# Split-precision float32r down projection in the layer-1 expert loop, with its operand buffers placed in the space of the summary rows

A Trainium2 kernel in raw Bass, reviewed for correctness before it was run.

## The reference

~~~python
import numpy as np
import jax
import jax.numpy as jnp
def _softmax(x, axis=-1):
    return jax.nn.softmax(x, axis=axis)
def _gelu(x):
    return jax.nn.gelu(x, approximate=True)
def _silu(x):
    return jax.nn.silu(x)
def _sigmoid(x):
    return jax.nn.sigmoid(x)
def _layernorm(x, axis=-1, eps=1e-05):
    m = jnp.mean(x, axis=axis, keepdims=True)
    v = jnp.var(x, axis=axis, keepdims=True)
    return (x - m) / jnp.sqrt(v + eps)
def _scatter_add(tgt, idx, src, axis=0):
    return tgt.at[idx].add(src)
def _segment_sum(src, seg, n):
    return jax.ops.segment_sum(src, seg, n)
kernel_name = 'mk_flamingo_gated_d2_seqx_r4_99f862'
def setup_inputs(seed: int=0):
    np.random.seed(seed)
    _w = jnp.asarray
    def _rec_inputs():
        import jax
        import jax.numpy as jnp
        _rk = jax.random.key(seed)
        x = -0.0002928 + 1 * jax.random.normal(jax.random.fold_in(_rk, 1), (4, 512, 512), jnp.float32)
        _lenS = 512 - jax.random.randint(jax.random.fold_in(_rk, 7), (4,), 0, max(1, 512 // 4) + 1, jnp.int32)
        _lenS2 = 512 - jax.random.randint(jax.random.fold_in(_rk, 8), (4,), 0, max(1, 512 // 4) + 1, jnp.int32)
        _ctx_2048P = jax.random.normal(jax.random.fold_in(_rk, 11), (4, 16, 512), jnp.float32)
        _ctx_2048c = jax.random.dirichlet(jax.random.fold_in(_rk, 511), 0.3 * jnp.ones((16,), jnp.float32), (4, 512))
        _ctx_2048t = jnp.einsum('bsk,bkd->bsd', _ctx_2048c, _ctx_2048P)
        _ctx_2048t = _ctx_2048t * jax.lax.rsqrt(jnp.mean(jnp.square(_ctx_2048t)) + 1e-12) * 0.953939
        ctx_2048 = -1.39393e-06 + 0.999914 * (_ctx_2048t + 0.3 * jax.random.normal(jax.random.fold_in(_rk, 611), (4, 512, 512), jnp.float32))
        _g = jax.random.normal(jax.random.fold_in(_rk, 9001), (2, 2), jnp.float32)
        _g = jnp.sign(_g) * jnp.maximum(jnp.abs(_g), 1.0) + (_g == 0) * 1.0
        g_xattn = _g[0]
        g_ffn = _g[1]
        return (x, ctx_2048, g_xattn, g_ffn)
    x, ctx_2048, g_xattn, g_ffn = _rec_inputs()
    def _L0_xattn_setup():
        import jax, jax.numpy as jnp
        import numpy as np
        import math
        N_HEADS = 8
        key = jax.random.key(seed)
        k1, k2, k3 = jax.random.split(key, 3)
        N, W, T, S = (4, 128, 512, 512)
        q = jax.random.normal(k1, (N, W, T), dtype=jnp.float32)
        k = jax.random.normal(k2, (N, W, S), dtype=jnp.float32)
        v = jax.random.normal(k3, (N, W, S), dtype=jnp.float32)
        return {'q': q, 'k': k, 'v': v}
    _L0_xattn_all = _L0_xattn_setup()
    _L0_xattn_in = {k: v for k, v in _L0_xattn_all.items() if k in ()}
    del _L0_xattn_all
    def _L0_ffn_setup():
        import jax, jax.numpy as jnp
        import numpy as np
        B, S, D = (4, 512, 512)
        E, K, M = (8, 2, 256)
        key = jax.random.key(seed)
        k0, k1, k2, k3, k4 = jax.random.split(key, 5)
        d_scale = D ** (-0.5)
        m_scale = M ** (-0.5)
        return {'x': jax.random.normal(k0, (B, S, D), jnp.float32), 'w_gate': jax.random.normal(k1, (D, E), jnp.float32) * d_scale, 'wi_0': jax.random.normal(k2, (E, D, M), jnp.float32) * d_scale, 'wi_1': jax.random.normal(k3, (E, D, M), jnp.float32) * d_scale, 'wo': jax.random.normal(k4, (E, M, D), jnp.float32) * m_scale}
    _L0_ffn_all = _L0_ffn_setup()
    _L0_ffn_in = {k: v for k, v in _L0_ffn_all.items() if k in ('w_gate', 'wi_0', 'wi_1', 'wo')}
    del _L0_ffn_all
    def _L1_xattn_setup():
        import jax, jax.numpy as jnp
        import numpy as np
        from jax import lax
        LN_EPS = 1e-05
        key = jax.random.key(seed)
        ks = jax.random.split(key, 8)
        B, S, T, D = (4, 128, 512, 512)
        scale = 0.02
        return {'Z': jax.random.normal(ks[0], (B, S, D), dtype=jnp.float32), 'kv': jax.random.normal(ks[1], (B, T, D), dtype=jnp.float32), 'decay': jnp.float32(0.9), 'W_in': jax.random.normal(ks[2], (D, D), dtype=jnp.float32) * scale, 'b_in': jnp.zeros((D,), dtype=jnp.float32), 'W_out': jax.random.normal(ks[3], (D, D), dtype=jnp.float32) * scale, 'b_out': jnp.zeros((D,), dtype=jnp.float32), 'gamma': jnp.ones((D,), dtype=jnp.float32), 'beta': jnp.zeros((D,), dtype=jnp.float32)}
    _L1_xattn_all = _L1_xattn_setup()
    _L1_xattn_in = {k: v for k, v in _L1_xattn_all.items() if k in ('decay', 'W_in', 'b_in', 'W_out', 'b_out', 'gamma', 'beta')}
    del _L1_xattn_all
    def _L1_ffn_setup():
        import jax, jax.numpy as jnp
        import numpy as np
        B, T, D = (2, 256, 512)
        E, K, H = (64, 4, 128)
        S, HS = (2, H * K)
        CAP = 128
        key = jax.random.key(seed)
        ks = jax.random.split(key, 9)
        scale = 0.02
        return {'x': jax.random.normal(ks[0], (B, T, D), jnp.float32), 'Wr': jax.random.normal(ks[1], (D, E), jnp.float32) * scale, 'router_bias': jnp.zeros((E,), jnp.float32), 'Wg': jax.random.normal(ks[2], (E, D, H), jnp.float32) * scale, 'Wu': jax.random.normal(ks[3], (E, D, H), jnp.float32) * scale, 'Wd': jax.random.normal(ks[4], (E, H, D), jnp.float32) * scale, 'Sg': jax.random.normal(ks[5], (S, D, HS), jnp.float32) * scale, 'Su': jax.random.normal(ks[6], (S, D, HS), jnp.float32) * scale, 'Sd': jax.random.normal(ks[7], (S, HS, D), jnp.float32) * scale}
    _L1_ffn_all = _L1_ffn_setup()
    _L1_ffn_in = {k: v for k, v in _L1_ffn_all.items() if k in ('Wr', 'router_bias', 'Wg', 'Wu', 'Wd', 'Sg', 'Su', 'Sd')}
    del _L1_ffn_all
    return {'x': x, 'ctx_2048': ctx_2048, 'g_xattn': g_xattn, 'g_ffn': g_ffn, 'L0_ffn_w_gate': _L0_ffn_in['w_gate'], 'L0_ffn_wi_0': _L0_ffn_in['wi_0'], 'L0_ffn_wi_1': _L0_ffn_in['wi_1'], 'L0_ffn_wo': _L0_ffn_in['wo'], 'L1_xattn_decay': _L1_xattn_in['decay'], 'L1_xattn_W_in': _L1_xattn_in['W_in'], 'L1_xattn_b_in': _L1_xattn_in['b_in'], 'L1_xattn_W_out': _L1_xattn_in['W_out'], 'L1_xattn_b_out': _L1_xattn_in['b_out'], 'L1_xattn_gamma': _L1_xattn_in['gamma'], 'L1_xattn_beta': _L1_xattn_in['beta'], 'L1_ffn_Wr': _L1_ffn_in['Wr'], 'L1_ffn_router_bias': _L1_ffn_in['router_bias'], 'L1_ffn_Wg': _L1_ffn_in['Wg'], 'L1_ffn_Wu': _L1_ffn_in['Wu'], 'L1_ffn_Wd': _L1_ffn_in['Wd'], 'L1_ffn_Sg': _L1_ffn_in['Sg'], 'L1_ffn_Su': _L1_ffn_in['Su'], 'L1_ffn_Sd': _L1_ffn_in['Sd']}
def reference(x, ctx_2048, g_xattn, g_ffn, L0_ffn_w_gate, L0_ffn_wi_0, L0_ffn_wi_1, L0_ffn_wo, L1_xattn_decay, L1_xattn_W_in, L1_xattn_b_in, L1_xattn_W_out, L1_xattn_b_out, L1_xattn_gamma, L1_xattn_beta, L1_ffn_Wr, L1_ffn_router_bias, L1_ffn_Wg, L1_ffn_Wu, L1_ffn_Wd, L1_ffn_Sg, L1_ffn_Su, L1_ffn_Sd):
    import jax
    import jax.numpy as jnp
    def _L0_xattn_ref(q, k, v):
        import jax, jax.numpy as jnp
        import numpy as np
        import math
        N_HEADS = 8
        bs, width, T = q.shape
        S = k.shape[-1]
        ch = width // N_HEADS
        qh = q.reshape(bs * N_HEADS, ch, T)
        kh = k.reshape(bs * N_HEADS, ch, S)
        vh = v.reshape(bs * N_HEADS, ch, S)
        scale = 1.0 / math.sqrt(ch)
        attn = jnp.einsum('bct,bcs->bts', qh * scale, kh * scale)
        attn = jax.nn.softmax(attn, axis=-1)
        out = jnp.einsum('bts,bcs->bct', attn, vh)
        return out.reshape(bs, width, T)
    def _L0_ffn_ref(x, w_gate, wi_0, wi_1, wo):
        import jax, jax.numpy as jnp
        import numpy as np
        B, S, D = (4, 512, 512)
        E, K, M = (8, 2, 256)
        b, s, d = x.shape
        e = w_gate.shape[1]
        xf = x.reshape(-1, d)
        logits = jnp.dot(xf, w_gate)
        top_logits, top_idx = jax.lax.top_k(logits, K)
        weights = jax.nn.softmax(top_logits, axis=-1)
        flat_idx = top_idx.reshape(-1)
        sort_order = jnp.argsort(flat_idx)
        token_ids = sort_order // K
        sorted_x = jnp.take(xf, token_ids, axis=0)
        group_sizes = jnp.bincount(flat_idx, length=E).astype(jnp.int32)
        h0 = jax.lax.ragged_dot(sorted_x, wi_0, group_sizes)
        h1 = jax.lax.ragged_dot(sorted_x, wi_1, group_sizes)
        inter = jax.nn.silu(h0) * h1
        out_sorted = jax.lax.ragged_dot(inter, wo, group_sizes)
        unsort = jnp.argsort(sort_order)
        out = jnp.take(out_sorted, unsort, axis=0).reshape(-1, K, d)
        out = jnp.einsum('tkd,tk->td', out, weights)
        return out.reshape(b, s, d)
    def _L1_xattn_ref(Z, kv, decay, W_in, b_in, W_out, b_out, gamma, beta):
        import jax, jax.numpy as jnp
        import numpy as np
        from jax import lax
        LN_EPS = 1e-05
        B, T, D = kv.shape
        K = jax.nn.sigmoid(decay)
        x = jnp.einsum('btd,ed->bte', kv, W_in) + b_in
        def scan_fn(s, xt):
            s = K * s + xt
            return (s, s)
        s0 = jnp.zeros((B, D), dtype=kv.dtype)
        _, states = lax.scan(scan_fn, s0, jnp.swapaxes(x, 0, 1))
        states = jnp.swapaxes(states, 0, 1)
        proj = jnp.einsum('btd,ed->bte', states, W_out) + b_out
        summary = jnp.mean(proj, axis=1, keepdims=True)
        y = Z + summary
        mu = jnp.mean(y, axis=-1, keepdims=True)
        var = jnp.mean((y - mu) ** 2, axis=-1, keepdims=True)
        return (y - mu) / jnp.sqrt(var + LN_EPS) * gamma + beta
    def _L1_ffn_ref(x, Wr, router_bias, Wg, Wu, Wd, Sg, Su, Sd):
        import jax, jax.numpy as jnp
        import numpy as np
        B, T, D = (2, 256, 512)
        E, K, H = (64, 4, 128)
        S, HS = (2, H * K)
        CAP = 128
        Bx, Tx, Dx = x.shape
        N = Bx * Tx
        flat = x.reshape(N, Dx)
        logits = flat @ Wr + router_bias
        scores = jax.nn.softmax(logits, axis=-1)
        topk_scores, topk_idx = jax.lax.top_k(scores, K)
        topk_scores = topk_scores / topk_scores.sum(-1, keepdims=True)
        eid = topk_idx.reshape(-1)
        w = topk_scores.reshape(-1)
        tok = jnp.repeat(jnp.arange(N), K)
        oh = jax.nn.one_hot(eid, E, dtype=jnp.int32)
        pos = (jnp.cumsum(oh, axis=0) * oh).sum(-1) - 1
        valid = pos < CAP
        xb = jnp.zeros((E, CAP, Dx), x.dtype).at[eid, pos].set(flat[tok], mode='drop')
        h = jax.nn.silu(jnp.einsum('ecd,edh->ech', xb, Wg)) * jnp.einsum('ecd,edh->ech', xb, Wu)
        yb = jnp.einsum('ech,ehd->ecd', h, Wd)
        y = yb[eid, jnp.minimum(pos, CAP - 1)] * (w * valid)[:, None]
        out = jnp.zeros((N, Dx), x.dtype).at[tok].add(y)
        hs = jax.nn.silu(jnp.einsum('nd,sdh->nsh', flat, Sg)) * jnp.einsum('nd,sdh->nsh', flat, Su)
        out = out + jnp.einsum('nsh,shd->nd', hs, Sd)
        return out.reshape(Bx, Tx, Dx)
    x = x + jnp.tanh(g_xattn[0]) * _L0_xattn_ref(_layernorm(x, axis=-1), ctx_2048, ctx_2048)
    x = x + jnp.tanh(g_ffn[0]) * _L0_ffn_ref(_layernorm(x, axis=-1), L0_ffn_w_gate, L0_ffn_wi_0, L0_ffn_wi_1, L0_ffn_wo)
    x = x + jnp.tanh(g_xattn[1]) * _L1_xattn_ref(_layernorm(x, axis=-1), ctx_2048, L1_xattn_decay, L1_xattn_W_in, L1_xattn_b_in, L1_xattn_W_out, L1_xattn_b_out, L1_xattn_gamma, L1_xattn_beta)
    x = x + jnp.tanh(g_ffn[1]) * _L1_ffn_ref(_layernorm(x, axis=-1), L1_ffn_Wr, L1_ffn_router_bias, L1_ffn_Wg, L1_ffn_Wu, L1_ffn_Wd, L1_ffn_Sg, L1_ffn_Su, L1_ffn_Sd)
    return x
_drawn_inputs = setup_inputs
def setup_inputs(seed=0):
    import zlib
    import numpy as np
    out = dict(_drawn_inputs(seed))
    spreads = {'g_ffn': (-1.0, 0.6),
     'L1_xattn_b_in': (0.0, 0.1),
     'L1_xattn_b_out': (0.0, 0.1),
     'L1_xattn_gamma': (1.0, 0.2),
     'L1_xattn_beta': (0.0, 0.1),
     'L1_ffn_router_bias': (0.0, 0.714)}
    factors = {'L1_ffn_Wr': 3.794, 'L1_ffn_Wg': 3.732, 'L1_ffn_Wu': 3.674, 'L1_ffn_Wd': 3.62}
    for name, (base, spread) in spreads.items():
        noise = np.random.default_rng([zlib.crc32(name.encode()), seed]).standard_normal(out[name].shape)
        drawn = base * np.exp(spread * noise) if base else spread * noise
        out[name] = jnp.asarray(drawn.astype(out[name].dtype))
    for name, factor in factors.items():
        out[name] = (out[name] * factor).astype(out[name].dtype)
    return out
~~~

## The kernel before

This version passed the check below.

Parts that the change does not touch are left out, as marked.

~~~python
from contextlib import ExitStack
import concourse.bass as bass
from concourse import mybir
F32 = mybir.dt.float32
F32R = mybir.dt.float32r
BF16 = mybir.dt.bfloat16
I32 = mybir.dt.int32
U32 = mybir.dt.uint32
ALU = mybir.AluOpType
ACT = mybir.ActivationFunctionType
AX = mybir.AxisListType
P = 128
B, SEQ, D = 4, 512, 512
TILES = B * SEQ // P
TPB = SEQ // P
DB = D // P
HEAD = 64
E0, M0 = 8, 256
E1, H1, TOP1, CAP1 = 64, 128, 4, 128
NSH, HSH = 2, 512
LN_EPS = 1e-5
E0_STRIDE = B * SEQ + P
L0_TILES = 40
DUMMY_ROW = E0 * E0_STRIDE
TAB0_ROWS = DUMMY_ROW + E0 * P
ZERO_CHUNKS = 2 * E0
W_RING = 12
W_EARLY = 9
X_RING = 8
X_EARLY = 4
XW = D + 16
NO_TOKEN = 1 << 20
SUMS = 2
def need(eng, sem, value, alone=0):
    if not isinstance(value, int):
        if alone:
            eng.wait_ge(sem, alone)
        eng.wait_ge(sem, value)
    elif value > 0:
        eng.wait_ge(sem, value)
def row(t, k):
    if isinstance(k, int):
        return t[:, k, :]
    return t[:, bass.ds(k, 1), :].rearrange("p o d -> p (o d)")
def valid(*tiles, n=TILES):
    return all(not isinstance(k, int) or 0 <= k < n for k in tiles)
def steps(eng, step, n, ring, lead, tail):
    first, last = max(-(-lead // ring), -(-4 // ring)), (n - lead) // ring
    for i in range(-lead, first * ring):
        step(i, i // ring, i % ring)
    with eng.Fori(first, last) as u:
        for c in range(ring):
            step(u * ring + c, u, c)
    for i in range(last * ring, n + tail):
        step(i, i // ring, i % ring)
def build(nc, A, out):
    ctx = ExitStack()
    with ctx:
        def sb(name, shape, dt=F32, c=ctx, side=None):
            return c.enter_context(nc.sbuf_tensor(name, shape, dt, side=side))
        bank = [ctx.enter_context(nc.psum_tensor(f"bank{n}", [P, 512], F32)) for n in range(8)]
        x_sb = sb("x_sb", [P, TILES, D])
        ident = sb("ident", [P, P])
        identb = sb("identb", [P, P], BF16)
        onesb = sb("onesb", [P, P], BF16)
        before = sb("before", [P, P], BF16)
        iota_e = sb("iota_e", [P, E1])
        base0 = sb("base0", [P, E0])
        base1 = sb("base1", [P, E1])
        rowid = sb("rowid", [P, 1])
        gates = sb("gates", [P, 4])
        top0 = sb("top0", [P, TILES, 2])
        slot0 = sb("slot0", [P, TILES, 2], I32)
        take0 = sb("take0", [P, TILES, 2], I32)
        summary = sb("summary", [P, B, D])
        mstate = sb("mstate", [P, DB, B])
        tinfo = sb("tinfo", [1, L0_TILES, 2], I32)
        bin_col = sb("bin_col", [P, DB])
        tab0 = nc.dram_tensor("tab0", (TAB0_ROWS, D), F32, kind="Internal").ap()
        ytab0 = nc.dram_tensor("ytab0", (L0_TILES * P, D), F32, kind="Internal").ap()
        tab1 = nc.dram_tensor("tab1", (E1 * CAP1, XW), F32, kind="Internal").ap()
        sums1 = nc.dram_tensor("sums1", (B * SEQ, D), F32, kind="Internal").ap()
        out_rows = out.rearrange("b t d -> (b t) d")
        out_begun = ctx.enter_context(nc.semaphore("out_begun"))
        arena0 = ExitStack()
        later = ExitStack()
        with arena0:
            w01 = sb("w01", [P, E0 * DB, 2 * M0], F32, arena0, "right")
            wo0 = sb("wo0", [P, E0 * (M0 // P), D], F32, arena0, "right")
            s_w0 = arena0.enter_context(nc.semaphore("weights0_loaded"))
            s_padded = ctx.enter_context(nc.semaphore("table0_padded"))
            s_padded_too = ctx.enter_context(nc.semaphore("table0_padded_too"))
            s_zero1 = ctx.enter_context(nc.semaphore("table1_zeroed"))
            s_win = ctx.enter_context(nc.semaphore("w_in_loaded"))
            scattered0 = [ctx.enter_context(nc.semaphore(f"scattered_{n}")) for n in ("even", "odd")]
            T = dict(locals())
            held = ExitStack()
            with held:
                T["zeros"] = sb("zeros", [P, XW], F32, held)
                T["chosen"] = sb("chosen", [P, 2, E0], BF16, held)
                T["ccol"] = sb("ccol", [P, 2, TPB], F32, held)
                T["ucol"] = sb("ucol", [P, DB, B], F32, held)
                T["ones"] = sb("ones", [P, E0], F32, held)
                T["win"], T["wout"] = (sb(n, [P, DB, D], F32, held) for n in ("win", "wout"))
                attention(nc, A, T)
            later.__enter__()
            T["s_ws"] = later.enter_context(nc.semaphore("shared_weights_loaded"))
            staged = ExitStack()
            staged.__enter__()
            T["stage_all"] = sb("stage_up", [P, NSH * DB * HSH + TPB * (XW - D)], F32, staged)
            T["stage_up"] = T["stage_all"][:, 0:NSH * DB * HSH].rearrange("p (s w) -> p s w", s=NSH)
            mixture0(nc, A, T)
        with later:
            with staged:
                T["stage_gate"] = sb("stage_gate", [P, NSH, DB * HSH], F32, staged)
                T["y0"] = sb("y0", [P, TPB, 2, D], F32, staged)
                T["hidden"] = T["stage_gate"][:].rearrange("p s (n t) -> p (s n) t", t=SEQ)
                T["s_w1"] = [staged.enter_context(nc.semaphore(f"m1_loaded_{n}")) for n in range(W_RING)]
                T["w_sd"] = sb("w_sd", [P, NSH, DB, HSH], F32, later, "right")
                T["flat_hi"], T["flat_lo"] = (sb(n, [P, DB, SEQ], F32R, later, "right") for n in ("flat_hi", "flat_lo"))
                splits = ExitStack()
                T["w_hi"], T["w_lo"] = (sb(n, [P, NSH, 2, DB * HSH], F32R, splits, "right") for n in ("w_hi", "w_lo"))
                def ring():
                    splits.close()
                    T["w1"] = sb("m1_w", [P, W_RING - 3, 3, D], F32, later, "right")
                T["ring"] = ring
                middle(nc, A, T)
                experts(nc, A, T)
def attention(nc, A, T):
    c = ExitStack()
    with c:
        def sb(name, shape, dt=F32):
            return c.enter_context(nc.sbuf_tensor(name, shape, dt))
        def sem(name):
            return c.enter_context(nc.semaphore(name))
# ... lines 136 to 186 left out
        k_hi, k_lo, q_parts = (parts.enter_context(nc.sbuf_tensor(n, [P, 2, 2, D], F32R)) for n in ("k_hi", "k_lo", "q_parts"))
# ... lines 188 to 211 left out
        NA = 3
        SMALL = 16 * 4
# ... lines 214 to 234 left out
        def _(sp):
# ... lines 236 to 254 left out
            def behind(u):
# ... lines 256 to 260 left out
                for n in range(2):
                    chunk = t1[u * 2 + n] if isinstance(u, int) else \
                        t1[bass.ds(u * 2 + n, 1)].rearrange("o p r d -> p (o r) d")
                    sp.dma_start(chunk, zeros[:].unsqueeze(1).broadcast_to(
                        [P, E1 * CAP1 // (ZERO_CHUNKS * P), XW])).then_inc(s_zero1, 16)
                chunk = sums[u] if isinstance(u, int) else sums[bass.ds(u, 1)].rearrange("o p r d -> p (o r) d")
                sp.dma_start(chunk, zeros[:, 0:D].unsqueeze(1).broadcast_to(
# ... lines 268 to 282 left out
            sp.dma_start(bin_col[:], A["L1_xattn_b_in"].rearrange("(b p) -> p b", p=P),
                         allow_slow_non_contiguous=True).then_inc(s_bias, 16)
            sp.wait_ge(k_lo_ready, TILES)
            load_context(0)
# ... lines 287 to 372 left out
        def _(pe):
# ... lines 374 to 379 left out
            pe.wait_ge(col_ready, 1)
            nc.tensor.matmul(pM[:, 0:TPB], flip, ccol[:, 0, :], start=True, stop=True).then_inc(col_full, 1)
            pe.wait_ge(wsel_ready, 1)
            def weighted_context(tiles):
# ... lines 384 to 390 left out
            def counts():
                nc.tensor.matmul(pS[0][:, 0:E0], onesb[:], mask[:, (TILES - 1) % 2, :], start=True, stop=False)
                nc.tensor.matmul(pS[0][:, 0:E0], onesb[:], chosen[:, (TILES - 1) % 2, :], start=False,
                                 stop=True).then_inc(cnt_full, 1)
            def weights_sum():
                for j in range(TPB):
# ... lines 397 to 425 left out
            def rough(k, s, m):
                h, t = m // 4, m % 4
                need(pe, pm_read, k * 8 + m)
                nc.tensor.matmul(pM[:], q_parts[:, s, h, t * P:t * P + P], k_hi[:, s, h, :],
                                 start=True, stop=True).then_inc(pm_full, 1)
            def step(i, u, odd):
                s, o = odd, 1 - odd
# ... lines 433 to 435 left out
                for b in range(4):
                    if valid(i):
                        scores(i, s, b)
                    if b == 0 and valid(i - 3):
                        need(pe, mask_ready, i - 2)
                        nc.tensor.matmul(pT[:, 0:E0], before[:], mask[:, o, :], start=True, stop=False)
                        nc.tensor.matmul(pT[:, 0:E0], onesb[:], chosen[:, o, :], start=False,
                                         stop=True).then_inc(pos_full, 1)
                        if isinstance(i, int) and i == TILES + 1:
                            weights_sum()
# ... lines 446 to 489 left out
        def _(act):
# ... lines 491 to 493 left out
            def step(i, u, odd):
                s, o = odd, 1 - odd
                for b in range(4):
# ... lines 497 to 503 left out
                    if b == 0 and valid(i - 1):
                        need(act, x1_ready, i - 1)
                        need(act, p_used, i * 8)
                        nc.scalar.copy(attn[0:HEAD, :], pO[o * 2][HEAD:P, :])
                        nc.scalar.copy(attn[HEAD:P, :], pO[o * 2 + 1][0:HEAD, :]).then_inc(sums_ready, 1)
                    if b == 1 and valid(i - 1):
                        for h in range(2):
# ... lines 511 to 513 left out
                    if b == 0 and valid(i - 2):
                        need(act, xnT_full, i - 1)
                        nc.scalar.copy(xnT[:].rearrange("p d t -> p (d t)"), pT[:]).then_inc(xnT_ready, 1)
                    if b == 3 and valid(i + 2):
                        need(act, qk_done, i + 1)
# ... lines 519 to 535 left out
            act.wait_ge(ctx_summed, 1)
            nc.scalar.copy(urow[:], pM[0:B, :]).then_inc(urow_ready, 1)
            act.wait_ge(uT_full, 1)
            nc.scalar.copy(ucol[:].rearrange("p n b -> p (n b)"), pM[:, 0:DB * B])
        @block.vector
        def _(dve):
# ... lines 542 to 559 left out
            def rough_max(k, s, m):
# ... lines 561 to 563 left out
                nc.vector.tensor_reduce(negmax[:, s, m:m + 1], pM[:], AX.X, ALU.max,
                                        negate=True).then_inc(pm_read, 1)
            def largest(k):
                need(dve, lg_full, k + 1)
# ... lines 568 to 692 left out
def mixture0(nc, A, T):
    c = ExitStack()
    with c:
        def sb(name, shape, dt=F32):
            return c.enter_context(nc.sbuf_tensor(name, shape, dt))
        def sem(name):
            return c.enter_context(nc.semaphore(name))
        bank, ident, tinfo, w01, wo0 = T["bank"], T["ident"], T["tinfo"], T["w01"], T["wo0"]
        N, MB = L0_TILES, M0 // P
        RING = 4
        AHEAD = RING - 1
        HALF = DB // 2
# ... lines 705 to 757 left out
        def _(pool):
            def step(i, u, q):
                e = expert(pool, tinfo, i)
                for m in range(MB):
                    need(pool, dn_hi_ready, i * MB + (m + 1))
                    nc.gpsimd.tensor_tensor(dn_lo[:, m, :], row(wo0, e * MB + m), dn_hi[:, m, :],
                                            ALU.subtract).then_inc(dn_lo_ready, 1)
            steps(pool, step, N, RING, 0, 0)
        @block.tensor
        def _(pe):
            def step(i, u, q):
# ... lines 769 to 795 left out
                if valid(i - 1, n=N):
                    need(pe, inT_ready, i)
                    need(pe, y_ready, i - 2)
                    for m in range(MB):
                        need(pe, dn_lo_ready, (i - 1) * MB + (m + 1))
                        for part, (h, w) in enumerate(((in_hi, dn_hi), (in_lo, dn_hi), (in_hi, dn_lo))):
                            last = nc.tensor.matmul(pY[o][:], h[:, o, m, :], w[:, m, :], start=(m == 0 and part == 0),
                                                    stop=(m == MB - 1 and part == 2))
                        last.then_inc(y_full if m == MB - 1 else dn_used, 1)
                if isinstance(i, int) and i == -1:
                    pe.wait_ge(mrow_ready, 1)
# ... lines 807 to 815 left out
        def _(act):
            act.wait_ge(T["s_w0"], 16 * 3 * E0)
            def first_half(i):
                need(act, half_used, i)
                e = expert(act, tinfo, i)
                nc.scalar.copy(up_hi[:, 0:HALF, :], blocks(w01, e * DB, HALF)).then_inc(up_hi_ready, 1)
                return e
            def second_half(e):
                nc.scalar.copy(up_hi[:, HALF:DB, :], blocks(w01, e * DB + HALF, HALF)).then_inc(up_hi_ready, 1)
            second_half(first_half(0))
            nc.scalar.activation(act_g[0:1, 0:1], ident[0:1, 0:1], ACT.Silu)
            def step(i, u, q):
                s, o = q % 2, 1 - q % 2
                if valid(i + 1, n=N):
                    need(act, xT_full, i + 2)
                    need(act, h_full, i)
                    nc.scalar.copy(x_hi[:, o].rearrange("p d t -> p (d t)"), pX[o][:]).then_inc(x_hi_ready, 1)
                    e = first_half(i + 1) if valid(i, n=N) else None
                if valid(i, n=N):
                    need(act, h_full, i + 1)
                    need(act, in_ready, i)
                    nc.scalar.activation(act_g[:], pH[s][:, 0:M0], ACT.Silu).then_inc(g_ready, 1)
                if valid(i + 1, n=N) and valid(i, n=N):
                    second_half(e)
                if valid(i, n=N):
                    e = expert(act, tinfo, i)
                    for m in range(MB):
                        need(act, y_full if m == MB - 1 else dn_used, i)
                        nc.scalar.copy(dn_hi[:, m, :], row(wo0, e * MB + m)).then_inc(dn_hi_ready, 1)
                if valid(i - 1, n=N):
                    need(act, y_full, i)
                    need(act, stored[o], (u * (RING // 2) + (q - 1) // 2) * 16)
                    nc.scalar.copy(y[:, o, :], pY[o][:]).then_inc(y_ready, 1)
            steps(act, step, N, RING, 1, 1)
        @block.vector
        def _(dve):
            def split_up(i, e, half):
                at = slice(half * HALF, half * HALF + HALF)
                need(dve, up_hi_ready, 2 * i + (half + 1))
                nc.vector.tensor_tensor(up_lo[:, at, :], blocks(w01, e * DB + half * HALF, HALF), up_hi[:, at, :],
                                        ALU.subtract).then_inc(up_lo_ready, 1)
            def step(i, u, q):
                s, o = q % 2, 1 - q % 2
                if valid(i - 1, n=N):
# ... lines 860 to 864 left out
                    nc.vector.tensor_tensor(in_lo[:, o].rearrange("p m t -> p (m t)"), pI[o][:, 0:M0], hi,
                                            ALU.subtract).then_inc(inT_ready, 1)
                if valid(i + 1, n=N):
                    need(dve, x_hi_ready, i + 2)
                    nc.vector.tensor_tensor(x_lo[:, o].rearrange("p d t -> p (d t)"), pX[o][:],
                                            x_hi[:, o].rearrange("p d t -> p (d t)"), ALU.subtract).then_inc(x_lo_ready, 1)
                if isinstance(i, int) and i == -1:
                    dve.wait_ge(mrow_full, 2)
# ... lines 873 to 887 left out
            dve.wait_ge(mrow_full, 1)
            nc.vector.tensor_copy(mrow, pY[0][0:B, :]).then_inc(mrow_ready, 1)
            steps(dve, step, N, RING, 1, 1)
def expert(eng, tinfo, i):
    at = tinfo[0:1, i, 1:2] if isinstance(i, int) else tinfo[0:1, bass.ds(i, 1), 1:2].rearrange("p o d -> p (o d)")
    return eng.value_load(at, min_val=0, max_val=E0 - 1)
def middle(nc, A, T):
    c = ExitStack()
    with c:
        def sb(name, shape, dt=F32):
            return c.enter_context(nc.sbuf_tensor(name, shape, dt))
        def sem(name):
            return c.enter_context(nc.semaphore(name))
# ... lines 901 to 963 left out
        SPLITS = [(w, s) for w in (1, 0) for s in range(NSH)]
        groups_done = B - 1
        NORMED = ((4, 7), (0, 7))
# ... lines 967 to 1004 left out
        def _(pool):
# ... lines 1006 to 1024 left out
            def dispatch(g, tiles):
                pool.wait_ge(slot_ready, g + 1)
                for j in tiles:
                    for k in range(TOP1):
                        nc.gpsimd.indirect_dma_start(
                            T["tab1"], bass.IndirectOffsetOnAxis(slot1[:, j, k:k + 1], 0), flat[:, j, :], None,
                            bounds_check=E1 * CAP1 - 1, oob_is_err=False).then_inc(scattered, 16)
            def sum_up(n):
                inverse_std(stat(n - 1, 0))
                for j in range(TPB):
                    if n == 1 and j == 0:
                        pool.wait_ge(summary_ready, B)
                    pool.wait_ge(z_ready, (n - 1) * TPB + j + 1)
                    nc.gpsimd.tensor_tensor(z[:, j, :], z[:, j, :], summary[:, n, :], ALU.add).then_inc(y_ready, 1)
                for j in range(TPB):
                    nc.gpsimd.tensor_tensor(x_sb[:, n * TPB + j, :], x_sb[:, n * TPB + j, :], beta[:],
                                            ALU.add).then_inc(xb_ready, 1)
                inverse_std(stat(n - 1, 1))
            def keep_low(n):
                inverse_std(stat(n - 1, 2))
                for j in range(TPB):
                    pool.wait_ge(fT_ready, TPB * n + j + 1)
                    cols = slice(j * P, j * P + P)
                    nc.gpsimd.tensor_tensor(flat_lo[:, :, cols], flatTt[:, j], flat_hi[:, :, cols],
                                            ALU.subtract).then_inc(fT_kept, 1)
            gather(0, range(TPB))
            for k in range(3):
# ... lines 1052 to 1071 left out
        def _(pe):
# ... lines 1073 to 1075 left out
            def summary_row(b):
                if b == 0:
                    pe.wait_ge(srow_ready, 1)
                nc.tensor.matmul(row_bank[b][:], ident[0:B, b:b + 1].broadcast_to([B, P]), srow,
                                 start=True, stop=True).then_inc(rows_full, 1)
            def mixed(j):
                pe.wait_ge(diag_ready, j + 1)
# ... lines 1083 to 1089 left out
            def with_beta(j):
# ... lines 1091 to 1093 left out
                nc.tensor.matmul(x2_bank[j][:], ident[:], beta[:], start=False, stop=True,
                                 skip_group_check=True).then_inc(x2b_full, 1)
            def transposed(g, j):
                need(pe, flat_ready, g * TPB + (j + 1))
# ... lines 1098 to 1172 left out
        def _(act):
# ... lines 1174 to 1177 left out
            def first_part(which):
                for w, s in which:
                    nc.scalar.copy(w_hi[:, s, w, :], stage[w][:, s, :]).then_inc(hi_ready, 1)
            def exp_weights(g):
                act.wait_ge(less_max, g + 1)
# ... lines 1183 to 1187 left out
            def summary_rows(bs):
                for b in bs:
                    act.wait_ge(rows_full, b + 1)
                    nc.scalar.copy(summary[:, b, :], row_bank[b][:]).then_inc(summary_ready, 1)
            def flat_tile(g, j):
                nc.scalar.activation(flat[:, j, 0:D], x_sb[:, g * TPB + j, :], ACT.Identity,
                                     scale=lnf[:, j, 0:1], bias=lnf[:, j, 1:2]).then_inc(flat_ready, 1)
            def turn(g, j):
                need(act, fT_full, g * TPB + (j + 1))
                nc.scalar.copy(flat_hi[:, :, j * P:j * P + P], turned(j)[:].rearrange("p (d t) -> p d t", d=DB))
                nc.scalar.copy(flatTt[:, j].rearrange("p d t -> p (d t)"), turned(j)[:]).then_inc(fT_ready, 1)
            act.wait_ge(T["s_ws"], 16 * NSH)
            first_part(SPLITS[0:1])
# ... lines 1201 to 1246 left out
        def _(dve):
            nc.vector.tensor_tensor(wtmp[:, 0, :], top0[:, :, 1], top0[:, :, 0], ALU.subtract).then_inc(wexp_ready, 1)
            def split(n):
                split_weights(nc.vector, dve, n).then_inc(lo_ready, 1)
            dve.wait_ge(wexp_ready, 2)
# ... lines 1252 to 1262 left out
            def choose(g):
# ... lines 1264 to 1272 left out
                nc.vector.tensor_tensor(wt1[:], m8[:, :, 0:TOP1], m8[:, :, 0:1].broadcast_to([P, TPB, TOP1]),
                                        ALU.subtract).then_inc(less_max, 1)
                dve.drain()
            def mark(g):
# ... lines 1277 to 1346 left out
            def keep(j):
                dve.wait_ge(fT_ready, j + 1)
                cols = slice(j * P, j * P + P)
                nc.vector.tensor_tensor(flat_lo[:, :, cols], flatTt[:, j], flat_hi[:, :, cols],
                                        ALU.subtract).then_inc(fT_kept, 1)
            def mix_in(a):
                tiles = (a, a + 1)
# ... lines 1354 to 1457 left out
            def step(g):
# ... lines 1459 to 1484 left out
                for j in range(TPB):
                    if with_down(g):
                        shared.add(dve, g, j, g * TPB + j, pY)
                if prepared(g):
                    choose(g + 1)
# ... lines 1490 to 1533 left out
    if n < 2:
        return T["y0"][:].rearrange("p j k d -> p (j k) d")[:, 3 * n:3 * n + 3, :]
    if n == 2:
        return T["stage_up"][:, 0].rearrange("p (b h) -> p b h", h=D)[:, 0:3, :]
    return T["w1"][:, n - 3]
def row_slot(T, n):
    if n < X_EARLY:
        return T["stage_all"][:, DB * HSH:].rearrange("p (j d) -> p j d", j=TPB)[:, n, :]
    return T["xb"][:, n - X_EARLY, :]
def load_rows(sp, T, e):
    sp.dma_start(row_slot(T, e % X_RING), T["tab1"][e * CAP1:(e + 1) * CAP1, :]).then_inc(T["s_w1"][e % W_RING], 16)
def load_expert(sp, A, T, n, e):
    slot = expert_slot(T, n)
    for k, name in enumerate(("L1_ffn_Wg", "L1_ffn_Wu", "L1_ffn_Wd")):
        if isinstance(e, int):
            w = A[name][e].rearrange("(p b) h -> p (b h)", p=P)
        else:
            w = A[name][bass.ds(e, 1)].rearrange("o (p b) h -> p (o b h)", p=P)
        sp.dma_start(slot[:, k, :], w).then_inc(T["s_w1"][n], 16)
def experts(nc, A, T):
    c = ExitStack()
    with c:
        def sb(name, shape, dt=F32):
            return c.enter_context(nc.sbuf_tensor(name, shape, dt))
        def sem(name):
            return c.enter_context(nc.semaphore(name))
        bank, ident = T["bank"], T["ident"]
        x_sb, hidden, w_sd = T["x_sb"], T["hidden"], T["w_sd"]
        RING = 8
        loaded = T["s_w1"]
        slots = [expert_slot(T, n) for n in range(W_RING)]
        up_w = [[t[:, k, :].rearrange("p (b h) -> p b h", b=DB) for k in range(2)] for t in slots]
        T["xb"] = sb("m1_x", [P, X_RING - X_EARLY, XW])
        rows_of = [row_slot(T, n)[:, 0:D].rearrange("t (p b) -> t b p", b=DB) for n in range(X_RING)]
        about = [row_slot(T, n)[:, D:XW] for n in range(X_RING)]
        META = 2 * RING
        token = sb("m1_token", [P, META], I32)
        weight = sb("m1_weight", [P, META])
        match = sb("m1_match", [P, TOP1])
        xT = T["y0"][:, TPB - 1].rearrange("p k (b t) -> p k b t", b=DB)
        spare = sb("m1_gh", [P, 4, CAP1])
        g, h = spare[:, 0:2], spare[:, 2:4]
        y = sb("m1_y", [P, RING, D])
        added = [sem(f"m1_added_{n}") for n in range(SUMS)]
        xT_full, xT_ready, h_full, g_ready, h_ready = (sem(n) for n in (
            "m1_xT_full", "m1_xT_ready", "m1_h_full", "m1_g_ready", "m1_h_ready"))
        y_full, y_ready = sem("m1_y_full"), sem("m1_y_ready")
        back_full, back_read = sem("shared_back_full"), sem("shared_back_read")
        pX, pH, pY, pB = bank[0:2], bank[2:4], bank[4:6], bank[6:8]
        CHUNKS = SharedExperts.CHUNKS
        BACK = 4
        PARTS = 4
        tables = T["sums1"], T["out_rows"]
        rest = T["summary"]
        rest_loaded, rest_ready, stored = sem("rest_loaded"), sem("rest_ready"), sem("out_stored")
        block = c.enter_context(nc.Block())
        def back_at(i):
            return divmod(i - BACK, CHUNKS) if 0 <= i - BACK < TPB * CHUNKS else None
        @block.sync
        def _(sp):
            for e in range(X_EARLY, X_RING - 1):
                load_rows(sp, T, e)
            for e in range(W_EARLY, W_RING - 1):
                load_expert(sp, A, T, e, e)
            for i in range(E1 + 1):
                e = i + X_RING - 1
                if e < E1:
                    need(sp, xT_full, i)
                    need(sp, y_ready, max(i - 1, min(i, 1)))
                    load_rows(sp, T, e)
                e = i + W_RING - 1
                if e < E1:
                    need(sp, y_full, i)
                    load_expert(sp, A, T, e % W_RING, e)
            sp.wait_ge(added[0], 16 * E1 // SUMS)
            sp.dma_start(rest[:], T["sums1"].rearrange("(t p) d -> p t d", p=P)[:, TILES - TPB:, :]).then_inc(rest_loaded, 16)
        @block.gpsimd
        def _(pool):
            pool.wait_ge(T["out_begun"], 16 * B)
            for e in range(E1):
                if e >= SUMS:
                    pool.wait_ge(added[e % SUMS], 16 * (e // SUMS))
                pool.wait_ge(y_ready, e + 1)
                nc.gpsimd.indirect_dma_start(
                    tables[e % SUMS], bass.IndirectOffsetOnAxis(token[:, e % META:e % META + 1], 0), y[:, e % RING, :], None,
                    bounds_check=B * SEQ - 1, oob_is_err=False, compute_op=ALU.add).then_inc(added[e % SUMS], 16)
            for s in range(SUMS):
                pool.wait_ge(added[s], 16 * E1 // SUMS)
            whole, part = (t.rearrange("(n p r) d -> n p (r d)", n=PARTS, p=P) for t in (T["out_rows"], T["sums1"]))
            for n in range(PARTS - 1):
                nc.gpsimd.dma_start(whole[n], part[n], max_dma_last_dim=2 * 4 * D, accum_op=ALU.add).then_inc(stored, 16)
            pool.wait_ge(rest_ready, 1)
            nc.gpsimd.dma_start(T["out_rows"].rearrange("(t p) d -> p t d", p=P)[:, TILES - TPB:, :], rest[:],
                                accum_op=ALU.add).then_inc(stored, 16)
            pool.wait_ge(stored, 16 * PARTS)
        @block.tensor
        def _(pe):
            for i in range(-1, E1 + 1):
                s, o = i % 2, 1 - i % 2
                if i + 1 < E1:
                    e = i + 1
                    pe.wait_ge(loaded[e % W_RING], 64 * (e // W_RING + 1))
                    need(pe, xT_ready, i)
                    for b in range(DB):
                        last = nc.tensor.transpose(pX[o][:, b * P:b * P + P],
                                                   rows_of[e % X_RING][:, b, :], ident[:])
                    last.then_inc(xT_full, 1)
                if valid(i, n=E1):
                    pe.wait_ge(xT_ready, i + 1)
                    need(pe, h_ready, i - 1)
                    for k, w in enumerate(up_w[i % W_RING]):
                        for b in range(DB):
                            last = nc.tensor.matmul(pH[s][:, k * CAP1:(k + 1) * CAP1], w[:, b, :], xT[:, s, b, :],
                                                    start=(b == 0), stop=(b == DB - 1))
                    last.then_inc(h_full, 1)
                    if back_at(i):
                        j, n = back_at(i)
                        if n == 0:
                            need(pe, back_read, j - 1)
                        last = nc.tensor.matmul(pB[j % 2][:], hidden[:, n, j * P:j * P + P],
                                                w_sd[:, n // (HSH // P), n % (HSH // P), :],
                                                start=(n == 0), stop=(n == CHUNKS - 1))
                        if n == CHUNKS - 1:
                            last.then_inc(back_full, 1)
                if valid(i - 1, n=E1):
                    pe.wait_ge(h_ready, i)
                    need(pe, y_ready, i - 2)
                    nc.tensor.matmul(pY[o][:], h[:, o, :], slots[(i - 1) % W_RING][:, 2, :],
                                     start=True, stop=True).then_inc(y_full, 1)
        @block.scalar
        def _(act):
            for i in range(-1, E1):
                s, o = i % 2, 1 - i % 2
                if i + 1 < E1:
                    act.wait_ge(xT_full, i + 2)
                    need(act, h_full, i)
                    nc.scalar.copy(xT[:, o].rearrange("p d t -> p (d t)"), pX[o][:]).then_inc(xT_ready, 1)
                if valid(i, n=E1):
                    act.wait_ge(h_full, i + 1)
                    need(act, h_ready, i - 1)
                    nc.scalar.activation(g[:, s, :], pH[s][:, 0:CAP1], ACT.Silu).then_inc(g_ready, 1)
        @block.vector
        def _(dve):
            for i in range(E1 + 1):
                s, o = i % 2, 1 - i % 2
                if i < E1:
                    dve.wait_ge(g_ready, i + 1)
                    need(dve, y_full, i - 1)
                    nc.vector.tensor_tensor(h[:, s, :], g[:, s, :], pH[s][:, CAP1:2 * CAP1], ALU.mult).then_inc(h_ready, 1)
                    r, m = about[i % X_RING], i % META
                    nc.vector.scalar_tensor_tensor(match[:], r[:, 1:1 + TOP1], T["iota_e"][:, i:i + 1],
                                                   r[:, 1 + TOP1:1 + 2 * TOP1], ALU.is_equal, ALU.mult)
                    nc.vector.tensor_copy(token[:, m:m + 1], r[:, 0:1].bitcast(I32))
                    dve.drain()
                    nc.vector.tensor_reduce(weight[:, m:m + 1], match[:], AX.X, ALU.add)
                    dve.drain()
                if i >= 1:
                    dve.wait_ge(y_full, i)
                    if i > RING:
                        dve.wait_ge(added[(i - 1 - RING) % SUMS], 16 * ((i - 1 - RING) // SUMS + 1))
                    m = (i - 1) % META
                    nc.vector.tensor_scalar(y[:, (i - 1) % RING, :], pY[o][:], weight[:, m:m + 1], None,
                                            ALU.mult).then_inc(y_ready, 1)
                if back_at(i - 1) and back_at(i - 1)[1] == CHUNKS - 1:
                    j = back_at(i - 1)[0]
                    dve.wait_ge(back_full, j + 1)
                    if j == 0:
                        dve.wait_ge(T["out_begun"], 16 * B)
                    nc.vector.tensor_scalar(x_sb[:, (B - 1) * TPB + j, :], pB[j % 2][:], T["gates"][:, 3:4], None,
                                            ALU.mult).then_inc(back_read, 1)
            dve.wait_ge(rest_loaded, 16)
            nc.vector.tensor_tensor(rest[:], rest[:], x_sb[:, TILES - TPB:, :], ALU.add).then_inc(rest_ready, 1)
class SharedExperts:
    CHUNKS = NSH * HSH // P
    def __init__(self, nc, T, c, tag, hidden):
        self.nc, self.T = nc, T
        n = self.CHUNKS
        self.g = c.enter_context(nc.sbuf_tensor(f"sh_gate_{tag}", [P, 2, SEQ], F32))
        self.h = hidden
        self.up_full, self.g_ready, self.h_ready, self.y_full, self.y_read = (
            c.enter_context(nc.semaphore(f"sh_{s}_{tag}")) for s in ("up_full", "g_ready", "h_ready", "y_full", "y_read"))
    def up(self, pe, c, n, gate, up, cols, fresh, split=None):
        nc, T = self.nc, self.T
        s, at = n // (HSH // P), (n % (HSH // P)) * P
        if not fresh:
            need(pe, self.h_ready, c - 1)
        hi, lo = T["w_hi"][:, s], T["w_lo"][:, NSH - 1 - s]
        parts = (hi, T["flat_hi"]), (hi, T["flat_lo"]), (lo, T["flat_hi"])
        for k, out in ((1, up), (0, gate)):
            for part, (w, x) in enumerate(parts):
                if split and k == 0 and part == 2:
                    need(pe, *split)
                for d in range(DB):
                    wc = slice(d * HSH + at, d * HSH + at + P)
                    last = nc.tensor.matmul(out, w[:, k, wc], x[:, d, cols], start=(d == 0 and part == 0),
                                            stop=(d == DB - 1 and part == 2))
        last.then_inc(self.up_full, 1)
    def gate(self, act, c, n, gate, cols):
        need(act, self.up_full, c + 1)
        need(act, self.h_ready, c - 1)
        self.nc.scalar.activation(self.g[:, n % 2, cols], gate, ACT.Silu).then_inc(self.g_ready, 1)
    def product(self, dve, c, n, up, cols):
        need(dve, self.g_ready, c + 1)
        self.nc.vector.tensor_tensor(self.h[:, n, cols], self.g[:, n % 2, cols], up, ALU.mult).then_inc(self.h_ready, 1)
    def down(self, pe, r, j, pY, chunks):
        nc, sd = self.nc, self.T["w_sd"]
        need(pe, self.h_ready, chunks - 1)
        for n in range(self.CHUNKS):
            if j == 0 and n == self.CHUNKS - 1:
                need(pe, self.h_ready, chunks)
            s, b = n // (HSH // P), n % (HSH // P)
            last = nc.tensor.matmul(pY[j][:], self.h[:, n, j * P:j * P + P], sd[:, s, b, :],
                                    start=(n == 0), stop=(n == self.CHUNKS - 1))
        last.then_inc(self.y_full, 1)
    def add(self, dve, r, j, t, pY):
        x = row(self.T["x_sb"], t)
        need(dve, self.y_full, r * TPB + (j + 1))
        self.nc.vector.scalar_tensor_tensor(x, pY[j][:], self.T["gates"][:, 3:4], x, ALU.mult,
                                            ALU.add).then_inc(self.y_read, 1)
INPUTS = (
# ... lines 1754 to 1757 left out
def kernel(**inputs):
# ... lines 1759 to 1764 left out
    for name in INPUTS:
# ... lines 1766 to 1769 left out
        A[name] = nc.dram_tensor(f"in_{name}", a.shape, mybir.dt.from_np(a.dtype), kind="ExternalInput").ap()
    for name in ("W_in", "W_out"):
        a = np.ascontiguousarray(arrays[f"in_L1_xattn_{name}"].T)
        arrays[f"in_{name}_turned"] = a
        A[f"{name}_turned"] = nc.dram_tensor(f"in_{name}_turned", a.shape, F32, kind="ExternalInput").ap()
    turned = arrays["in_ctx_2048"].reshape(TILES, 2, HEAD, TPB, P).transpose(0, 4, 1, 3, 2)
    arrays["in_ctx_by_column"] = np.ascontiguousarray(turned)
    A["ctx_by_column"] = nc.dram_tensor("in_ctx_by_column", turned.shape, F32, kind="ExternalInput").ap()
    out = nc.dram_tensor("out", inputs["x"].shape, mybir.dt.float32, kind="ExternalOutput").ap()
# ... lines 1779 to 1782 left out
~~~

## The change

The routed experts' down projection changes from one fp32 matmul to three float32r matmuls over high and low parts: `h_hi*down_hi`, `h_lo*down_hi` and `h_hi*down_lo`. The Scalar engine rounds each expert's down weights to `down_hi`. The Vector engine makes `h_hi`, `h_lo` and `down_lo`, all in two alternating slots. SBUF is nearly full, so the 8 KiB of weight parts go into `split_space`, a float32r tensor laid over `summary`, whose rows the expert loop no longer needs.

~~~diff
--- before.py
+++ after.py
@@ -71,9 +71,12 @@
         gates = sb("gates", [P, 4])
         top0 = sb("top0", [P, TILES, 2])
         slot0 = sb("slot0", [P, TILES, 2], I32)
         take0 = sb("take0", [P, TILES, 2], I32)
-        summary = sb("summary", [P, B, D])
+        shared_space = ExitStack()
+        summary = sb("summary", [P, B, D], F32, shared_space)
+        shared_space.close()
+        split_space = sb("split_space", [P, B * D], F32R)
         mstate = sb("mstate", [P, DB, B])
         tinfo = sb("tinfo", [1, L0_TILES, 2], I32)
         bin_col = sb("bin_col", [P, DB])
         tab0 = nc.dram_tensor("tab0", (TAB0_ROWS, D), F32, kind="Internal").ap()
@@ -1572,13 +1575,18 @@
         match = sb("m1_match", [P, TOP1])
         xT = T["y0"][:, TPB - 1].rearrange("p k (b t) -> p k b t", b=DB)
         spare = sb("m1_gh", [P, 4, CAP1])
         g, h = spare[:, 0:2], spare[:, 2:4]
+        split = T["split_space"]
+        down_hi = split[:, 0:2 * D].rearrange("p (s d) -> p s d", s=2)
+        down_lo = split[:, 2 * D:4 * D].rearrange("p (s d) -> p s d", s=2)
+        h_hi, h_lo = (sb(f"m1_h_{n}", [P, 2, CAP1], F32R) for n in ("hi", "lo"))
         y = sb("m1_y", [P, RING, D])
         added = [sem(f"m1_added_{n}") for n in range(SUMS)]
         xT_full, xT_ready, h_full, g_ready, h_ready = (sem(n) for n in (
             "m1_xT_full", "m1_xT_ready", "m1_h_full", "m1_g_ready", "m1_h_ready"))
         y_full, y_ready = sem("m1_y_full"), sem("m1_y_ready")
+        down_hi_ready, down_lo_ready = sem("m1_down_hi_ready"), sem("m1_down_lo_ready")
         back_full, back_read = sem("shared_back_full"), sem("shared_back_read")
         pX, pH, pY, pB = bank[0:2], bank[2:4], bank[4:6], bank[6:8]
         CHUNKS = SharedExperts.CHUNKS
         BACK = 4
@@ -1657,10 +1665,12 @@
                             last.then_inc(back_full, 1)
                 if valid(i - 1, n=E1):
                     pe.wait_ge(h_ready, i)
                     need(pe, y_ready, i - 2)
-                    nc.tensor.matmul(pY[o][:], h[:, o, :], slots[(i - 1) % W_RING][:, 2, :],
-                                     start=True, stop=True).then_inc(y_full, 1)
+                    pe.wait_ge(down_lo_ready, i)
+                    for part, (a, w) in enumerate(((h_hi, down_hi), (h_lo, down_hi), (h_hi, down_lo))):
+                        last = nc.tensor.matmul(pY[o][:], a[:, o, :], w[:, o, :], start=(part == 0), stop=(part == 2))
+                    last.then_inc(y_full, 1)
         @block.scalar
         def _(act):
             for i in range(-1, E1):
                 s, o = i % 2, 1 - i % 2
@@ -1671,16 +1681,26 @@
                 if valid(i, n=E1):
                     act.wait_ge(h_full, i + 1)
                     need(act, h_ready, i - 1)
                     nc.scalar.activation(g[:, s, :], pH[s][:, 0:CAP1], ACT.Silu).then_inc(g_ready, 1)
+                    act.wait_ge(loaded[i % W_RING], 64 * (i // W_RING + 1))
+                    need(act, y_full, i - 1)
+                    nc.scalar.copy(down_hi[:, s, :], slots[i % W_RING][:, 2, :]).then_inc(down_hi_ready, 1)
         @block.vector
         def _(dve):
             for i in range(E1 + 1):
                 s, o = i % 2, 1 - i % 2
                 if i < E1:
                     dve.wait_ge(g_ready, i + 1)
                     need(dve, y_full, i - 1)
-                    nc.vector.tensor_tensor(h[:, s, :], g[:, s, :], pH[s][:, CAP1:2 * CAP1], ALU.mult).then_inc(h_ready, 1)
+                    nc.vector.tensor_tensor(h[:, s, :], g[:, s, :], pH[s][:, CAP1:2 * CAP1], ALU.mult)
+                    dve.drain()
+                    nc.vector.tensor_copy(h_hi[:, s, :], h[:, s, :])
+                    dve.drain()
+                    nc.vector.tensor_tensor(h_lo[:, s, :], h[:, s, :], h_hi[:, s, :], ALU.subtract).then_inc(h_ready, 1)
+                    dve.wait_ge(down_hi_ready, i + 1)
+                    nc.vector.tensor_tensor(down_lo[:, s, :], slots[i % W_RING][:, 2, :], down_hi[:, s, :],
+                                            ALU.subtract).then_inc(down_lo_ready, 1)
                     r, m = about[i % X_RING], i % META
                     nc.vector.scalar_tensor_tensor(match[:], r[:, 1:1 + TOP1], T["iota_e"][:, i:i + 1],
                                                    r[:, 1 + TOP1:1 + 2 * TOP1], ALU.is_equal, ALU.mult)
                     nc.vector.tensor_copy(token[:, m:m + 1], r[:, 0:1].bitcast(I32))
~~~

## The check

The check is the build for the chip, then a run in the instruction-level simulator with its race detector on. The run must end, and the outputs must be finite and agree with the reference within bounds. The ways it can end:

A. it passes
B. a data race: two accesses to the same memory (SBUF, PSUM or DRAM) that nothing orders, a PSUM bank conflict among them
C. a semaphore race: a wait that different increments can meet, or an increment or clear that is not ordered with a wait and can change what the wait sees
D. deadlock or hang: instructions wait on each other for ever, whether the build finds the cycle, the simulator stops, or the run times out
E. NaN or inf turns up in an output or on the way
F. wrong values: finite, but they differ from the reference by more than the check allows
G. a read of memory that was never written or still holds another tile's data, or an access out of bounds
H. the build refuses the kernel: no space, an operand or instruction that the hardware rules do not allow, or a check of the builder such as low-precision accumulation
I. the chip stops the program with an error

## The review, before the run

**Space.** `summary` is entered in `shared_space`, closed, and `split_space` of the same 8192 bytes per partition is allocated next. They therefore share an address. The long-lived tensors come to about 43.6 KB and the staged and right-side tensors to about 137.5 KB. The experts' own come to about 27 KB plus 2 KB for `h_hi` and `h_lo`, roughly 210,200 bytes in all. The SBUF page of the Trainium skill leaves about 208 KiB (212,992 bytes) usable, so it fits narrowly.

**Slot reuse of the parts.**
- ACT writes `down_hi[:, s]` after `need(act, y_full, i - 1)`, so expert i-2's three matmuls are done. Safe.
- DVE writes `h_hi`, `h_lo` and `down_lo` after `need(dve, y_full, i - 1)`. Safe.
- PE waits `h_ready >= i` and `down_lo_ready >= i`. The latter implies `down_hi_ready`, so all four operands are ordered before the reads. PE's `o` equals `(i-1) % 2`, the slot that was written.

**Same-engine dependencies.** `h`, then `h_hi`, then `h_lo` are separated by `dve.drain()`. `h_ready` now fires after `h_lo`, so the waits that free `pH` and `g` only become later.

**Weight ring.** SP reloads a slot after `need(sp, y_full, i)`. That matmul waited for `down_lo_ready`, so the new ACT and DVE reads of `slots[..][:, 2, :]` are finished.

**`loaded` semaphore.** ACT's `64 * (i // W_RING + 1)` matches three weight loads plus one row load. Rows of e+12 need `y_ready >= e+4` and weights of e+12 need `y_full >= e+1`. Both come after ACT's wait at e, so no later increment can stand in.

**Deadlock.** ACT trip i needs the transposes and up matmuls of PE trip i, and for its new `y_full` wait PE trip i-1. That needs DVE and ACT trip i-2 for h and the down parts, and DVE trip i-3 for `y_ready`. DVE trip i needs ACT trip i and PE trip i. No cycle.

**Shapes and numerics.** The stationary operand is [128,128], the moving operand [128,512], and output fills one bank. There is one start and one stop over the three parts, and every part is written through an F32R output. Dropping lo*lo matches the scheme already used elsewhere.

**The overlay, beginning.** `summary` is written and read in `middle`'s block. The block boundary that already protects reused arenas separates this from ACT's first `down_hi`.

**The overlay, end.** This place deserves the least trust. `rest = T["summary"]` is still used, and SP refills it while the expert loop may be running:

`sp.wait_ge(added[0], 16 * E1 // SUMS)`
`sp.dma_start(rest[:], ...)`

`added[0]` counts only even experts. Its 512 is reached by the scatter of expert 62, which Pool issues on `y_ready >= 63`. That comes from DVE trip 63, which needs only `y_full >= 63`, meaning expert 62's matmuls.

DVE wrote `down_lo[:, 1]` for expert 63 earlier in the same trip, after ACT's `down_hi`. Both writes are therefore ordered before the load.

PE's reads for expert 63 are not. They happen in PE trip 64 and are signalled only by `y_full = 64`, which leads to `y_ready = 64` and then `added[1]`. SP waits for none of these. Its last `y_full` wait is 52 (`i + 11 < 64`) and its last `y_ready` wait is 55.

The DMA overwrites all 8 KiB, including `down_hi[:, 1]` and `down_lo[:, 1]`, while three matmuls may be reading them. In time the scatter's latency probably hides this, and values would probably come out right. No semaphore orders the pair, though. Before the change this load was harmless, because nothing in `experts` touched `summary` until then. A wait for `y_full >= E1` before the load would close it.

A secondary doubt is the use of `summary` after its context closed. An allocator check could object, but nothing shown suggests one.

Chances: A 15%, B 72%, C 2%, D 2%, E 1%, F 2%, G 2%, H 4%, I 0%.
Forecast: B

## The result

The version failed with a data race.

~~~text
RaceCondition: Single-core race (core 0)
WRITE(summary) without proper synchronization with prior op READ(split_space) which is PE instruction #4438, but this WRITE is only synchronized with PE instructions through #4436. The current op is SDMA packets on HWDGE queue of SP (qSPDynamicHW) engines 0,1,2,3,4,5,6,7,8,9,10,11,12,13,14,15 (#525 on engine 0).
Prior Instruction I-10390 :  PE Matmult out=[dt.float32@bank5_set:[[512, 128], [1, 512]]] in=[dt.float32r@split_space_set+512:[[2048, 128], [1, 512]], dt.float32r@m1_h_lo_set+128:[[256, 128], [1, 128]]] start_tensor_calc=False stop_tensor_calc=False tile_size=(128, 128) tile_position=(0, 0) 
Current Instruction I-8624 :  SP DMACopy wait:S[m1_added_0]>=512 out=[dt.float32@summary_set:[[2048, 128], [512, 4], [1, 512]]] in=[dt.float32@sums1_set+786432:[[512, 128], [65536, 4], [1, 512]]] queue=qSPDynamicHW mode=Copy oob_is_err=True cce_op=AluOpType.bypass single_packet=False ant_dge_precooked=True  update:S[rest_loaded]+=16
~~~

## The repair

A later version passed the same check. Against the failing version:

~~~diff
--- before.py
+++ after.py
@@ -1608,18 +1608,19 @@
                 if e < E1:
                     need(sp, xT_full, i)
                     need(sp, y_ready, max(i - 1, min(i, 1)))
                     load_rows(sp, T, e)
                 e = i + W_RING - 1
                 if e < E1:
                     need(sp, y_full, i)
                     load_expert(sp, A, T, e % W_RING, e)
             sp.wait_ge(added[0], 16 * E1 // SUMS)
+            sp.wait_ge(y_full, E1)
             sp.dma_start(rest[:], T["sums1"].rearrange("(t p) d -> p t d", p=P)[:, TILES - TPB:, :]).then_inc(rest_loaded, 16)
         @block.gpsimd
         def _(pool):
             pool.wait_ge(T["out_begun"], 16 * B)
             for e in range(E1):
                 if e >= SUMS:
                     pool.wait_ge(added[e % SUMS], 16 * (e // SUMS))
                 pool.wait_ge(y_ready, e + 1)
                 nc.gpsimd.indirect_dma_start(
~~~

## Why

**The fault.** The change lays the new weight parts over `summary`: `summary = sb("summary", [P, B, D], F32, shared_space)`, `shared_space.close()`, then `split_space`. `down_hi` fills its first 1024 columns and `down_lo` the other 1024. The expert loop still has a late user of the old name, `rest = T["summary"]`, and SP fills all of it:

`sp.wait_ge(added[0], 16 * E1 // SUMS)`
`sp.dma_start(rest[:], ...)`

The first line was enough while `summary` lay idle during the expert loop. After the change the same bytes hold the last experts' weight parts.

**The arithmetic.** `added[0]` counts the scatters of even experts, 32 of them, so 512 is reached with expert 62. Pool issues that scatter after `pool.wait_ge(y_ready, e + 1)`, that is `y_ready >= 63`. DVE gives the 63rd `y_ready` in its trip 63 after `dve.wait_ge(y_full, i)`, which is `y_full >= 63`: expert 62's matmuls.

Expert 63's three matmuls are issued in PE trip 64 and signal only the 64th `y_full`. That leads to the 64th `y_ready` and to `added[1]`. SP waits for none of these; its last wait on `y_full` is 52 and on `y_ready` 55.

**The message.** The earlier read is `split_space_set+512` with `m1_h_lo_set+128`, into `bank5`. Offset 512 is `down_hi[:, 1, :]`, offset 128 is `h_lo[:, 1, :]`, and bank 5 is `pY[1]`. With `start_tensor_calc=False stop_tensor_calc=False` this is the middle part, `(h_lo, down_hi)`, of an odd expert.

Every odd expert up to 61 is already ordered before the load, so it is expert 63. The write is the `rest` load, waiting on `S[m1_added_0]>=512`, with `sums1_set+786432`: 1536 × 512, the row where the last four tiles begin.

"Synchronized … through #4436", with #4438 as the offender, fits #4436 being expert 62's last matmul and #4437 expert 63's first. That numbering is inferred. The message names one read. By the code the other two matmuls of expert 63 are equally unordered, and the third reads `down_lo[:, 1]`, also overwritten. Why the tool named the middle one is not shown.

**The writers.** ACT's `down_hi` and DVE's `down_lo` for expert 63 are not part of the race. DVE's trip 63 writes `down_lo` after `dve.wait_ge(down_hi_ready, i + 1)` and before it gives the 63rd `y_ready`, so both are ordered before the load.

**The repair.** The one added line, `sp.wait_ge(y_full, E1)`, removes the fault. `y_full` rises once per expert, on the third matmul. PE completes matmuls in program order, so 64 means every read of `split_space` is over. It is a real ordering edge and not a silencing of the detector. It adds no cycle: expert 63's matmuls wait for nothing that SP issues after this point. The repaired version passed the check.

Waiting on `added[1]` for 512 as well would also imply the 64th `y_full`, at the price of waiting for the last scatter (not run).

The evidence does not settle whether the bytes would actually have changed under the matmul in the simulator. The detector stops on missing order, and no output of the failing version is shown.

## On a chip

The order is missing on the chip too, and the Trainium skill's overview page calls unsynchronised concurrent access to the same memory a real hazard: a load that landed early would replace expert 63's weight parts and give finite wrong sums. Harm is unlikely in practice, because by the code expert 63's matmuls can start about when expert 62's scatter is issued, and the DMA page puts a fixed cost of about 2 µs on a DMA. Nothing shown measured that margin on a chip.

## The review in hindsight

The review was right, and the deciding step was asking for the exact value behind SP's wait: "`added[0]` counts only even experts. Its 512 is reached by the scatter of expert 62". From there it separated the writers of `split_space`, which are ordered through DVE trip 63, from PE's reads for expert 63, which are not. The tool named one of those reads.

It found the place by following the old name of the overlaid bytes into `experts`, to `rest = T["summary"]`, a line that the diff does not touch. Its secondary doubt, that an allocator check might object to a name used after its context closed, did not come about: the run reached the race detector in the simulator. The repair is the very wait it proposed, `y_full >= E1`.

## What to carry to other kernels

When a new buffer is laid over an old one, search for every later use of the old name, aliases such as `rest` included, and check each against the new buffer's last reader as well as its last writer. A wait that sufficed while the space was idle has to be counted again. Where completions are split over alternating semaphores, a full count on one does not show that the other half is finished: here the even semaphore at 512 did not cover expert 63's matmuls.
